# A change to a kernel

A Trainium2 kernel in raw Bass. Each change is traced through the code before it is run; then its result is given, and at the end why.

## The inputs

From the reference program:

~~~python
kernel_name = 'mk_adj_ffn_d1_adj_r2_6b087c'
~~~

The reference program's inputs, by name, type and shape:

~~~text
x: float32 [128, 64, 256]
adj: float32 [128, 64, 64]
L0_gnn_Wq: float32 [256, 256]
L0_gnn_bq: float32 [256]
L0_gnn_Wk: float32 [256, 256]
L0_gnn_bk: float32 [256]
L0_gnn_Wv: float32 [256, 256]
L0_gnn_bv: float32 [256]
L0_gnn_Wo: float32 [256, 256]
L0_gnn_bo: float32 [256]
L0_ffn_Wg: float32 [256, 8]
L0_ffn_W1: float32 [8, 256, 256]
L0_ffn_b1: float32 [8, 256]
L0_ffn_W2: float32 [8, 256, 256]
L0_ffn_b2: float32 [8, 256]
L0_ffn_gamma: float32 [8, 256]
L0_ffn_beta: float32 [8, 256]
~~~

## The kernel

This version passes the check below. Parts that the changes do not touch are left out, as marked.

~~~python
from contextlib import ExitStack
import concourse.bass as bass
from concourse import mybir
F32 = mybir.dt.float32
BF16 = mybir.dt.bfloat16
I32 = mybir.dt.int32
U32 = mybir.dt.uint32
ALU = mybir.AluOpType
ACT = mybir.ActivationFunctionType
AX_X = mybir.AxisListType.X
P = 128
EPS = 1e-5
def gnn_moe_layer_kernel(nc, x, adj, Wq, bq, Wk, bk, Wv, bv, Wo, bo, Wg, W1, b1, W2, b2, gamma, beta, out):
    B, S, D = x.shape
# ... lines 15 to 17 left out
    E, _, F = W1.shape
    T = B * S
    KC = D // P
    BJ = 4
    BT = BJ * P
    NBLK = T // BT
    NT = T // P
    R = 4
    GPT = P // S
    GT = 256
    GS = GT // P
    K = 2
# ... lines 30 to 33 left out
    NG = (K * T - GT) // GT + E
# ... lines 35 to 39 left out
    outt = out.rearrange("b s d -> (b s) d").rearrange("(i j p) d -> i p j d", j=BJ, p=P)
# ... lines 41 to 43 left out
    with ExitStack() as ctx:
        def sb(name, shape, dt=F32):
            return ctx.enter_context(nc.sbuf_tensor(name, shape, dt))
        def sem(name):
            return ctx.enter_context(nc.semaphore(name))
        bank = [ctx.enter_context(nc.psum_tensor(f"bank{n}", [P, 512], F32)) for n in range(8)]
        SBK = bank[0:4]
        W0, W1b, W2b = bank[4], bank[5], bank[7]
        RB = bank[6]
        ident = sb("ident", [P, P])
# ... lines 54 to 59 left out
        cols = sb("cols", [P, 22])
# ... lines 61 to 67 left out
        we = sb("we", [P, E, 4, 256])
        b2B = sb("b2B", [P, E, D])
        gaB = sb("gaB", [P, E, D])
        beB = sb("beB", [P, E, D])
        gates = sb("gates", [P, NT, K])
        x2 = sb("x2", [P, NT, D])
# ... lines 74 to 76 left out
        xT = sb("xT", [P, KC, BT])
        qT = sb("qT", [P, KC, BT])
        kT = sb("kT", [P, KC, BT])
        vb = sb("vb", [P, BJ * GPT, R, 2, Dh])
# ... lines 81 to 83 left out
        pT = sb("pT", [P, R, BT])
# ... lines 85 to 107 left out
        gd = sb("gd", [P, BJ])
        gx = sb("gx", [P, BJ])
# ... lines 110 to 119 left out
        gexp = sb("gexp", [1, NG])
        gprev = sb("gprev", [1, NG])
        tabf = sb("tabf", [1, 2, NG])
        tab = sb("tab", [1, 2, NG], I32)
        padf = sb("padf", [1, E])
# ... lines 125 to 130 stand in the diff
        yva = sb("yva", [P, GS])
# ... lines 132 to 138 stand in the diff
        consts = sem("consts")
        dconst = sem("dconst")
        wo_perm = sem("wo_perm")
# ... lines 142 to 158 left out
        qk_done = sem("qk_done")
        v_ps = sem("v_ps")
        v_done = sem("v_done")
        s_ps = sem("s_ps")
# ... lines 163 to 170 left out
        pT_done = sem("pT_done")
        c_ps = sem("c_ps")
        c_done = sem("c_done")
        o_ps = sem("o_ps")
        res_done = sem("res_done")
# ... lines 176 to 178 left out
        h_done = sem("h_done")
# ... lines 180 to 183 left out
        gd_done = sem("gd_done")
        gx_done = sem("gx_done")
        dst_done = sem("dst_done")
        ids_done = sem("ids_done")
        scattered = sem("scattered")
        cnt_ps = sem("cnt_ps")
# ... lines 190 to 196 stand in the diff
        m_done = sem("m_done")
        y_ps = sem("y_ps")
        yb = sem("yb")
        y_read = sem("y_read")
# ... lines 201 to 227 stand in the diff
        block = ctx.enter_context(nc.Block())
        SETUP_LOADS = 4 + 3 + KC + 2
        EXPERT_LOADS = 4 + 3
# ... lines 231 to 234 left out
        def _(sp):
            def load(dst_, src_):
                sp.dma_start(dst_, src_).then_inc(setup_in, 16)
# ... lines 238 to 262 left out
            with sp.Fori(1, NBLK) as i:
# ... lines 264 to 267 left out
                sp.dma_start(adjs[:, :, :], adjt[bass.ds(i, 1)].rearrange("o p j d -> (o p) j d")).then_inc(adj_in, 16)
            sp.wait_ge(tab_done, 1)
            sp.wait_ge(scattered, 16 * BJ * K * NBLK)
            sp.wait_ge(pads_out, 32)
            for e in range(E):
                at = sp.value_load(padi[0:1, e:e + 1], min_val=e * CAP, max_val=e * CAP + T)
                sp.dma_start(rows[bass.ds(at, GT), :], rows[PAD0 + (E + e) * GT:PAD0 + (E + e + 1) * GT, :]).then_inc(pads_out, 16)
            sp.wait_ge(pads_out, 32 + 16 * E)
            def load_group(g, b):
                at = sp.value_load(tab[0:1, 0, bass.ds(g, 1)], min_val=0, max_val=PAD0 + (E - 1) * GT)
# ... lines 278 to 284 stand in the diff
            with sp.Fori(0, (NG - 3) // 2) as m:
# ... lines 286 to 307 stand in the diff
            def const(ins):
                ins.then_inc(consts, 1)
            const(pool.memset(ident[:, :], 0.0))
# ... lines 311 to 326 left out
            def x_plus_bo(i):
                wait_apart(pool, x_in, 16 * i + 16)
                pool.tensor_tensor(x2[:, bass.ds(i * BJ, BJ), :], xin[:, :, :],
                                   boB[:, :].unsqueeze(1).to_broadcast([P, BJ, D]), ALU.add).then_inc(xbo_done, 1)
# ... lines 331 to 340 left out
            def carry(i):
                if not isinstance(i, int) or i > 0:
                    wait_apart(pool, scattered, 16 * BJ * K * i)
                pool.tensor_copy(row[:, :, :, D:D + 1].bitcast(I32).rearrange("p j k o -> p j (k o)"),
                                 ids[:, bass.ds(i * BJ, BJ), :]).then_inc(ids_done, 1)
            def scatter(i):
# ... lines 347 to 349 left out
                wait_apart(pool, row2_done, i + 1)
                for j in range(BJ):
                    for k in range(K):
# ... lines 353 to 361 stand in the diff
                    scale_mask(i + 1)
                if not first:
                    carry(i - 1)
# ... lines 365 to 406 stand in the diff
            dve.memset(onesf[:, :], 1.0).then_inc(dconst, 1)
            dve.memset(one8[:, :], 1.0).then_inc(dconst, 1)
            dve.memset(run[:, :], 0.0).then_inc(dconst, 1)
# ... lines 410 to 412 left out
            for f in range(KC):
                for c in range(KC):
                    o = smf[:, (f * KC + c) * P:(f * KC + c + 1) * P].rearrange("p (r hh d) -> p r hh d", r=2, hh=2)
                    ins = dve.tensor_copy(o, wo_nat[:, f, c])
# ... lines 417 to 422 left out
            def layernorm(n, src, which, s, out_, done):
# ... lines 424 to 438 left out
                dve.tensor_scalar(tmp[:, :], tmp[:, :], -0.5, 1.5, ALU.mult, ALU.add).then_inc(s, 1)
                dve.wait_ge(s, LN * n + 5)
                dve.tensor_tensor(rstd[:, :], tmp[:, :], rs0[:, :], ALU.mult).then_inc(s, 1)
                dve.wait_ge(s, LN * n + 6)
                for j in range(BJ):
                    ins = dve.tensor_scalar(out_(j), src(j), mv[:, j, 0:1], rstd[:, j:j + 1], ALU.subtract, ALU.mult)
                ins.then_inc(done, 1)
            def ln1(i):
                if not isinstance(i, int) or i > 0:
                    dve.wait_ge(xT_ps, KC * i)
# ... lines 449 to 461 stand in the diff
                layernorm(i, lambda j: x2[:, bass.ds(i * BJ + j, 1), :].rearrange("p o d -> p (o d)"), lambda n: LN2_AT(n),
                          ln2_s, lambda j: row[:, j, 0, 0:D], row_done)
            def mask_and_max(i):
                dve.wait_ge(adj_scaled, i + 1)
                dve.wait_ge(s_ps, i + 1)
                for r in range(R):
                    a = adjs[:, :, :].unsqueeze(2).to_broadcast([P, BJ, 2, S])
                    dve.tensor_tensor(sm[:, r, :].rearrange("p (j h k) -> p j h k", j=BJ, h=2),
                                      SBK[r][:, :].rearrange("p (j h k) -> p j h k", j=BJ, h=2), a, ALU.mult).then_inc(masked, 1)
# ... lines 471 to 473 left out
            def prob_sums(i):
                for r in range(R):
                    dve.wait_ge(exp_done, R * i + r + 1)
                    dve.tensor_reduce(sums[:, r, :], sm[:, r, :].rearrange("p (a k) -> p a k", k=S), AX_X, ALU.add).then_inc(sum_s, 1)
                    dve.wait_ge(sum_s, R * i + r + 1)
                    dve.reciprocal(sums[:, r, :], sums[:, r, :]).then_inc(rsum_done, 1)
# ... lines 480 to 501 left out
            def route_b(i):
# ... lines 503 to 524 left out
                dve.tensor_copy(gates[:, bass.ds(i * BJ, BJ), 0:1].rearrange("p j o -> p (j o)"), gs[:, :]).then_inc(rt, 1)
                dve.tensor_tensor(gates[:, bass.ds(i * BJ, BJ), 1:2].rearrange("p j o -> p (j o)"), gx[:, :], gs[:, :], ALU.mult).then_inc(rt, 1)
            def residual(i):
                for jj in range(2):
                    dve.wait_ge(xbo_done, i + 1)
                    dve.wait_ge(o_ps, 2 * i + jj + 1)
                    v = x2[:, bass.ds(i * BJ + 2 * jj, 2), :].rearrange("p j d -> p (j d)")
# ... lines 532 to 553 stand in the diff
            def t(ins):
                tn[0] += 1
                ins.then_inc(tb, 1)
# ... lines 557 to 571 left out
            t(dve.tensor_scalar(tabf[:, 0, :], gexp[:, :], float(CAPG), None, ALU.mult))
            t(dve.tensor_tensor(tabf[:, 0, :], tabf[:, 0, :], gprev[:, :], ALU.subtract))
            t(dve.tensor_tensor(tabf[:, 0, :], tabf[:, 0, :], iota_g[:, :], ALU.add))
# ... lines 575 to 618 stand in the diff
                    for j in range(BJ):
                        v = x2[:, bass.ds(i * BJ + j, 1), :].rearrange("p o d -> p (o d)")
                        g = gates[:, bass.ds(i * BJ + j, 1), k:k + 1].rearrange("p o k -> p (o k)")
                        ins = dve.scalar_tensor_tensor(v, rbuf[b][k][:, j, :], g, v, ALU.mult, ALU.add)
                    if k == 0:
# ... lines 624 to 632 stand in the diff
            def copy(o, i_, sem_):
                act.activation(o, i_, ACT.Copy).then_inc(sem_, 1)
            act.wait_ge(su_pe, 1)
            copy(cols[:, :], W0[:, 0:22], su_act)
# ... lines 637 to 641 left out
            def rsqrt_start(n):
                act.wait_ge(var_done, n + 1)
                act.activation(lnv[:, :], var[:, :], ACT.Ln).then_inc(lnv_done, 1)
                act.wait_ge(lnv_done, n + 1)
                act.activation(rs0[:, :], lnv[:, :], ACT.Exp, scale=-0.5).then_inc(rs0_done, 1)
# ... lines 647 to 657 left out
            def v_copies(i):
                for jj in range(2):
                    act.wait_ge(v_ps, 2 * i + jj + 1)
                    for g in range(GPT):
                        for hh in range(2):
                            src = (W1b, W2b)[jj][S * g:S * g + S, :].rearrange("p (j h r d) -> p j h r d", j=2, h=2, r=R)[:, :, hh]
                            o = vb[S * hh:S * hh + S, :, :, hh, :].rearrange("p (j g) r d -> p j g r d", g=GPT)[:, 2 * jj:2 * jj + 2, g]
                            ins = act.activation(o, src, ACT.Copy)
                    ins.then_inc(v_done, 1)
            def h_copies(i):
# ... lines 668 to 747 stand in the diff
            pe.wait_ge(setup_in, 16 * SETUP_LOADS)
            pe.transpose(W0[:, 0:22], small_rows[:, :], ident[0:22, 0:22]).then_inc(su_pe, 1)
            for n in range(4):
# ... lines 751 to 753 left out
                for c in range(KC):
                    for f in range(KC):
                        mm = pe.transpose(SBK[n][:, c * D + f * P:c * D + (f + 1) * P], nat[:, f, c * P:(c + 1) * P], ident[:, :])
# ... lines 757 to 762 left out
            pe.matmul(W1b[:, 0:D], onesf[:, :], boB[0:1, :], start=False, stop=True).then_inc(su_pe, 1)
            pe.wait_ge(su_act, 6)
            def x_transposes(i):
                pe.wait_ge(xn_done, i + 1)
                for c in range(KC):
# ... lines 768 to 784 stand in the diff
                    for c in range(KC):
                        mm = pe.matmul((W1b, W2b, W0, W1b)[m][:, :], (wqT, wkT)[m // 2][:, c, (m % 2) * P:(m % 2 + 1) * P],
                                       xT[:, c, :], start=(c == 0), stop=(c == KC - 1))
                    mm.then_inc(qk_ps, 1)
            def v(i):
# ... lines 790 to 795 stand in the diff
                        t0 = (2 * jj + j) * P
                        for c in range(KC):
                            mm = pe.matmul((W1b, W2b)[jj][:, j * D:(j + 1) * D], xT[:, c, t0:t0 + P], wvT[:, c, :],
                                           start=(c == 0), stop=(c == KC - 1))
                    mm.then_inc(v_ps, 1)
            def scores(i):
                pe.wait_ge(qk_done, 4 * i + 4)
                if not isinstance(i, int) or i > 0:
                    pe.wait_ge(pT_done, R * i)
                for j in range(BJ):
                    for g in range(GPT):
                        t0 = j * P + g * S
                        for hh in range(2):
                            for r in range(R):
                                mm = pe.matmul(SBK[r][S * g:S * g + S, (2 * j + hh) * S:(2 * j + hh + 1) * S],
# ... lines 811 to 819 stand in the diff
            def logits(i):
                pe.wait_ge(h_done, KC * i + KC)
                for j in range(BJ):
                    for c in range(KC):
                        mm = pe.matmul(RB[:, j * E:(j + 1) * E], hT2[:, c, j * P:(j + 1) * P], wg[:, c, :],
                                       start=(c == 0), stop=(c == KC - 1))
                mm.then_inc(lg_ps, 1)
# ... lines 827 to 836 left out
            def prob_transposes(i):
                for r in range(R):
                    pe.wait_ge(prob_done, R * i + r + 1)
# ... lines 840 to 862 stand in the diff
                    if jj == 1:
                        if last:
                            pe.wait_ge(h_done, KC * i)
                        else:
                            pe.wait_ge(v_done, 2 * i + 3)
                    for j in range(2):
                        t0 = (2 * jj + j) * P
                        for c in range(KC):
                            mm = pe.matmul((W0, W1b)[jj][:, j * D:(j + 1) * D], cT[:, c, t0:t0 + P], woT[:, c, :],
# ... lines 872 to 888 stand in the diff
            x_transposes(0)
            qk(0)
            v(0)
            body(0, True, False)
# ... lines 893 to 938 stand in the diff
def kernel(**inputs):
    import numpy as _np
# ... lines 941 to 945 left out
    for name in _INS:
        a = _np.ascontiguousarray(inputs[name])
        arrays[f"in_{name}_dram"] = a
        args.append(nc.dram_tensor(f"in_{name}_dram", a.shape, _mybir.dt.from_np(a.dtype), kind="ExternalInput").ap())
    for i, (shape, dtype) in enumerate(_OUTS):
        dt = _mybir.dt.from_np(_np.dtype(dtype))
        args.append(nc.dram_tensor(f"out_{i}_dram", shape, dt, kind="ExternalOutput").ap())
# ... lines 953 to 956 left out
~~~

## The check

Each version is built for the chip and then run in the instruction-level simulator with its race detector on. The run must end, and the outputs must be finite and agree with the reference within bounds. A version can fail by a data race, a semaphore race, a deadlock, NaN or inf, wrong values, a read of memory that it has not written, or a refusal by the build. The simulator fills memory that was never written with NaN and refuses most reads of bytes that still belong to an earlier tile.

## Change 1, to the kernel above

~~~diff
--- before.py
+++ after.py
@@ -125,6 +125,7 @@
         padi = sb("padi", [1, E], I32)
         pad_ids = sb("pad_ids", [P, 2 * E, GS, CARRY], I32)
         zrow = sb("zrow", [P, D])
+        places_kept = sb("places_kept", [P, NG, GS], I32)
         yidx = [sb("yidx0", [P, GS], I32), sb("yidx1", [P, GS], I32)]
         yst = sb("yst", [P, GS, 6])
         ymv = sb("ymv", [P, GS, 2])
@@ -132,7 +133,7 @@
         yln = sb("yln", [P, GS])
         yr0 = sb("yr0", [P, GS])
         ytm = sb("ytm", [P, GS])
-        yrs = sb("yrs", [P, GS])
+        yrs = [sb("yrs0", [P, GS]), sb("yrs1", [P, GS])]
         setup_in = sem("setup_in")
         experts_in = sem("experts_in")
         pads_out = sem("pads_out")
@@ -190,7 +191,7 @@
         tb = sem("tb")
         tab_done = sem("tab_done")
         g_in = [sem("g_in0"), sem("g_in1")]
-        w_cur = sem("w_cur")
+        w_cur = [sem("w1_cur"), sem("w2_cur")]
         gT_ps = sem("gT_ps")
         gT_done = sem("gT_done")
         m_ps = sem("m_ps")
@@ -201,27 +202,33 @@
         yvar = sem("yvar")
         ylnv = sem("ylnv")
         yrs0 = sem("yrs0")
-        yn_done = sem("yn_done")
+        yrs_done = sem("yrs_done")
+        ys_done = sem("ys_done")
+        kept = sem("kept")
         yidx_done = sem("yidx_done")
-        yg_done = sem("yg_done")
         yo_done = sem("yo_done")
-        y_out = sem("y_out")
-        r_in = [sem("r_in0"), sem("r_in1")]
+        y_out = [sem("y_out0"), sem("y_out1")]
+        r_in = [sem(f"r_in{b}") for b in range(4)]
         f_s = sem("f_s")
         f_done = sem("f_done")
         o_out = sem("o_out")
-        wc = [vb[:, :, :, :, :].rearrange("p a b c d -> p (a b c d)")[:, 0:1024].rearrange("p (k f) -> p k f", k=4),
-              vb[:, :, :, :, :].rearrange("p a b c d -> p (a b c d)")[:, 1024:2048].rearrange("p (k f) -> p k f", k=4)]
+        vbf = vb[:, :, :, :, :].rearrange("p a b c d -> p (a b c d)")
+        wc = [[vbf[:, 1024 * l + 512 * b:1024 * l + 512 * b + 512].rearrange("p (k f) -> p k f", k=2) for b in range(2)]
+              for l in range(2)]
         smf = sm[:, :, :].rearrange("p a b -> p (a b)")
         pTf = pT[:, :, :].rearrange("p a b -> p (a b)")
         gin = [smf[:, 0:GS * ROW].rearrange("p (s w) -> p s w", s=GS),
                smf[:, 1024:1024 + GS * ROW].rearrange("p (s w) -> p s w", s=GS)]
-        gT = xT[:, :, 0:GT]
-        mT = qT[:, :, 0:GT]
+        gT = [xT[:, :, 0:GT], xT[:, :, GT:2 * GT]]
+        mT = [qT[:, :, 0:GT], qT[:, :, GT:2 * GT]]
+        GTB, MB, YB = SBK[0:2], SBK[2:4], (W0, W1b)
         ybuf = [kT[:, 0, :].rearrange("p (s d) -> p s d", s=GS), kT[:, 1, :].rearrange("p (s d) -> p s d", s=GS)]
         yout = [pTf[:, 0:512].rearrange("p (s d) -> p s d", s=GS), pTf[:, 512:1024].rearrange("p (s d) -> p s d", s=GS)]
+        NR = 4
         rbuf = [[xin, xn], [cT[:, :, :].rearrange("p a (b d) -> p (a b) d", d=D),
                             hT2[:, :, :].rearrange("p a (b d) -> p (a b) d", d=D)]]
+        for flat in (smf, pTf):
+            rbuf.append([flat[:, 1024 * k:1024 * k + 1024].rearrange("p (j d) -> p j d", d=D) for k in range(K)])
         def wait_apart(eng, sem_, value):
             eng.wait_ge(sem_, value)
             eng.sem_inc(waits_passed, 1)
@@ -278,7 +285,7 @@
                 sp.dma_start(gin[b], rows[bass.ds(at, GT), :].rearrange("(s p) w -> p s w", p=P)).then_inc(g_in[b], 16)
             def next_group(g, n, b):
                 sp.wait_ge(gT_ps, n)
-                sp.wait_ge(yidx_done, n)
+                sp.wait_ge(kept, n)
                 load_group(g, b)
             load_group(0, 0)
             load_group(1, 1)
@@ -286,22 +293,17 @@
                 next_group(2 * m + 2, 2 * m + 1, 0)
                 next_group(2 * m + 3, 2 * m + 2, 1)
             next_group(NG - 1, NG - 2, 0)
-            sp.wait_ge(y_out, GS * 16 * NG)
+            for b in range(2):
+                sp.wait_ge(y_out[b], 16 * GS * ((NG + 1 - b) // 2))
             def load_results(i, b):
                 for k in range(K):
                     sp.dma_start(rbuf[b][k][:, :, :], res_t[k][bass.ds(i, 1)].rearrange("o p j d -> (o p) j d")).then_inc(r_in[b], 16)
-            load_results(0, 0)
-            load_results(1, 1)
-            with sp.Fori(0, NBLK // 2 - 1) as m:
-                for b in range(2):
-                    sp.wait_ge(f_done, 2 * m + b + 1)
-                    sp.dma_start(outt[bass.ds(2 * m + b, 1)].rearrange("o p j d -> (o p) j d"),
-                                 x2[:, bass.ds((2 * m + b) * BJ, BJ), :]).then_inc(o_out, 16)
-                    load_results(2 * m + b + 2, b)
-            for i in range(NBLK - 2, NBLK):
-                sp.wait_ge(f_done, i + 1)
-                sp.dma_start(outt[i], x2[:, i * BJ:(i + 1) * BJ, :]).then_inc(o_out, 16)
-            sp.wait_ge(o_out, 16 * NBLK)
+            for b in range(NR):
+                load_results(b, b)
+            with sp.Fori(0, NBLK // NR - 1) as m:
+                for b in range(NR):
+                    sp.wait_ge(f_done, NR * m + b + 1)
+                    load_results(NR * m + b + NR, b)
             sp.wait_ge(pads_out, 32 + 16 * E)
         @block.gpsimd
         def _(pool):
@@ -353,9 +355,7 @@
                         n = j * K + k
                         pool.indirect_dma_start(rows, bass.IndirectOffsetOnAxis(dst[:, n:n + 1], 0), row[:, j, k, :], None,
                                                 bounds_check=PAD0 - 1, oob_is_err=False).then_inc(scattered, 16)
-            def body(i, first, last):
-                if not last:
-                    x_plus_bo(i + 1)
+            def body(i, first=False, more=True, last=False):
                 sub_max(i)
                 if not last:
                     wait_apart(pool, masked, R * i + R)
@@ -365,42 +365,50 @@
                 normalise(i)
                 if not first:
                     scatter(i - 1)
+                if more:
+                    x_plus_bo(i + 2)
             pool.wait_ge(consts, NCONST)
             scale_mask(0)
             pool.wait_ge(su_act, SU_BO)
             x_plus_bo(0)
-            body(0, True, False)
-            with pool.Fori(1, NBLK - 1) as i:
-                body(i, False, False)
-            body(NBLK - 1, False, True)
+            x_plus_bo(1)
+            body(0, first=True)
+            with pool.Fori(1, NBLK - 2) as i:
+                body(i)
+            body(NBLK - 2, more=False)
+            body(NBLK - 1, more=False, last=True)
             carry(NBLK - 1)
             scatter(NBLK - 1)
-            def take_places(n, nb, b, used=True):
+            def keep_places(n, nb, b):
                 wait_apart(pool, g_in[b], 16 * nb + 16)
-                if used:
-                    wait_apart(pool, y_out, 16 * GS * (n - 1))
-                pool.tensor_copy(yidx[b][:, :], gin[b][:, :, D:D + 1].bitcast(I32).rearrange("p s o -> p (s o)")).then_inc(yidx_done, 1)
+                pool.tensor_copy(places_kept[:, bass.ds(n, 1), :].rearrange("p o s -> p (o s)"),
+                                 gin[b][:, :, D:D + 1].bitcast(I32).rearrange("p s o -> p (s o)")).then_inc(kept, 1)
             def finish(n, b):
-                pool.wait_ge(tab_done, 1)
                 e = pool.value_load(tab[0:1, 1, bass.ds(n, 1)], min_val=0, max_val=E - 1)
-                wait_apart(pool, yn_done, n + 1)
-                pool.tensor_tensor(yout[b], yout[b], gaB[:, bass.ds(e, 1), :].to_broadcast([P, GS, D]), ALU.mult).then_inc(yg_done, 1)
-                wait_apart(pool, yg_done, n + 1)
+                wait_apart(pool, kept, n + 1)
+                wait_apart(pool, ys_done, n + 1)
+                pool.tensor_copy(yidx[b][:, :], places_kept[:, bass.ds(n, 1), :].rearrange("p o s -> p (o s)")).then_inc(yidx_done, 1)
                 pool.tensor_tensor(yout[b], yout[b], beB[:, bass.ds(e, 1), :].to_broadcast([P, GS, D]), ALU.add).then_inc(yo_done, 1)
                 wait_apart(pool, yo_done, n + 1)
                 wait_apart(pool, yidx_done, n + 1)
                 for s in range(GS):
                     pool.indirect_dma_start(results, bass.IndirectOffsetOnAxis(yidx[b][:, s:s + 1], 0), yout[b][:, s, :], None,
-                                            bounds_check=K * T + 2 * E * GT - 1, oob_is_err=False).then_inc(y_out, 16)
+                                            bounds_check=K * T + 2 * E * GT - 1, oob_is_err=False).then_inc(y_out[b], 16)
             wait_apart(pool, scattered, 16 * BJ * K * NBLK)
-            take_places(0, 0, 0, used=False)
-            with pool.Fori(0, (NG - 1) // 2) as m:
-                take_places(2 * m + 1, m, 1)
-                finish(2 * m, 0)
-                take_places(2 * m + 2, m + 1, 0)
+            pool.wait_ge(tab_done, 1)
+            for n in range(4):
+                keep_places(n, n // 2, n % 2)
+            keep_places(4, 2, 0)
+            finish(0, 0)
+            with pool.Fori(0, (NG - 5) // 2) as m:
+                keep_places(2 * m + 5, m + 2, 1)
                 finish(2 * m + 1, 1)
-            finish(NG - 1, 0)
-            pool.wait_ge(y_out, 16 * GS * NG)
+                keep_places(2 * m + 6, m + 3, 0)
+                finish(2 * m + 2, 0)
+            for n in range(NG - 4, NG):
+                finish(n, n % 2)
+            for b in range(2):
+                pool.wait_ge(y_out[b], 16 * GS * ((NG + 1 - b) // 2))
         @block.vector
         def _(dve):
             dve.memset(vb[:, :, :, :, :].rearrange("p a b c d -> p (a b c d)"), 0.0).then_inc(dconst, 1)
@@ -449,13 +457,9 @@
                 wait_apart(dve, x_in, 16 * i + 16)
                 layernorm(i, lambda j: xin[:, j, :], lambda n: LN1_AT(n), ln1_s, lambda j: xn[:, j, :], xn_done)
             def LN1_AT(n):
-                if isinstance(n, int):
-                    return 1 if n == 0 else 2 * n
-                return 2 * n
+                return n + 1 if isinstance(n, int) and n < 2 else 2 * n - 1
             def LN2_AT(n):
-                if isinstance(n, int) and n == NBLK - 1:
-                    return 2 * NBLK
-                return 2 * n + 3
+                return NBLK + n + 1 if isinstance(n, int) and n >= NBLK - 2 else 2 * n + 4
             def ln2(i):
                 if not isinstance(i, int) or i > 0:
                     wait_apart(dve, scattered, 16 * BJ * K * i)
@@ -532,22 +536,23 @@
                     ins = dve.tensor_tensor(v, (W0, W1b)[jj][:, :], v, ALU.add)
                     ins.then_inc(res_done, 1)
                 wait_apart(dve, res_done, 2 * i + 2)
-            def body(i, first, last):
-                if not last:
-                    ln1(i + 1)
+            def body(i, first=False, more=True):
                 mask_and_max(i)
+                prob_sums(i)
+                if more:
+                    ln1(i + 2)
                 if not first:
                     route_a(i - 1)
-                prob_sums(i)
-                if not first:
                     route_b(i - 1)
                 residual(i)
                 ln2(i)
             ln1(0)
-            body(0, True, False)
-            with dve.Fori(1, NBLK - 1) as i:
-                body(i, False, False)
-            body(NBLK - 1, False, True)
+            ln1(1)
+            body(0, first=True)
+            with dve.Fori(1, NBLK - 2) as i:
+                body(i)
+            body(NBLK - 2, more=False)
+            body(NBLK - 1, more=False)
             route_a(NBLK - 1)
             route_b(NBLK - 1)
             tn = [0]
@@ -575,44 +580,42 @@
             t(dve.tensor_scalar(tabf[:, 0, :], tabf[:, 0, :], float(GT), None, ALU.mult))
             t(dve.tensor_scalar(tabf[:, 1, :], gexp[:, :], float(E - 1), None, ALU.min))
             dve.tensor_copy(tab[:, :, :], tabf[:, :, :]).then_inc(tab_done, 1)
-            YS = 9
-            def group(n, b, used=True):
+            def group(n, b):
                 e = dve.value_load(tab[0:1, 1, bass.ds(n, 1)], min_val=0, max_val=E - 1)
+                if not isinstance(n, int) or n > 1:
+                    dve.wait_ge(ys_done, n - 1)
                 dve.wait_ge(y_ps, n + 1)
-                dve.tensor_tensor(ybuf[b], RB[:, :].rearrange("p (s d) -> p s d", s=GS),
+                dve.tensor_tensor(ybuf[b], YB[b][:, :].rearrange("p (s d) -> p s d", s=GS),
                                   b2B[:, bass.ds(e, 1), :].to_broadcast([P, GS, D]), ALU.add).then_inc(y_read, 1)
                 wait_apart(dve, y_read, n + 1)
                 for q in range(GS):
                     ins = dve.bn_stats(yst[:, q, :], ybuf[b][:, q, :])
                 ins.then_inc(yb, 1)
-                wait_apart(dve, yb, 6 * n + 1)
+                wait_apart(dve, yb, YS * n + 1)
                 for q in range(GS):
                     ins = dve.bn_aggr(ymv[:, q, :], yst[:, q, :])
                 ins.then_inc(yb, 1)
-                dve.wait_ge(yb, 6 * n + 2)
+                dve.wait_ge(yb, YS * n + 2)
                 dve.tensor_scalar(yva[:, :], ymv[:, :, 1], EPS, None, ALU.add).then_inc(yvar, 1)
+                for q in range(GS):
+                    dve.scalar_tensor_tensor(ybuf[b][:, q, :], ybuf[b][:, q, :], ymv[:, q, 0:1],
+                                             gaB[:, bass.ds(e, 1), :].rearrange("p o d -> p (o d)"), ALU.subtract, ALU.mult)
                 dve.wait_ge(yrs0, n + 1)
                 dve.tensor_tensor(ytm[:, :], yva[:, :], yr0[:, :], ALU.mult).then_inc(yb, 1)
-                dve.wait_ge(yb, 6 * n + 3)
+                dve.wait_ge(yb, YS * n + 3)
                 dve.tensor_tensor(ytm[:, :], ytm[:, :], yr0[:, :], ALU.mult).then_inc(yb, 1)
-                dve.wait_ge(yb, 6 * n + 4)
+                dve.wait_ge(yb, YS * n + 4)
                 dve.tensor_scalar(ytm[:, :], ytm[:, :], -0.5, 1.5, ALU.mult, ALU.add).then_inc(yb, 1)
-                dve.wait_ge(yb, 6 * n + 5)
-                dve.tensor_tensor(yrs[:, :], ytm[:, :], yr0[:, :], ALU.mult).then_inc(yb, 1)
-                dve.wait_ge(yb, 6 * n + 6)
-                if used:
-                    dve.wait_ge(y_out, 16 * GS * (n - 1))
-                for q in range(GS):
-                    ins = dve.tensor_scalar(yout[b][:, q, :], ybuf[b][:, q, :], ymv[:, q, 0:1], yrs[:, q:q + 1], ALU.subtract, ALU.mult)
-                ins.then_inc(yn_done, 1)
+                dve.wait_ge(yb, YS * n + 5)
+                dve.tensor_tensor(yrs[b][:, :], ytm[:, :], yr0[:, :], ALU.mult).then_inc(yrs_done, 1)
+            YS = 5
             dve.wait_ge(tab_done, 1)
             dve.wait_ge(experts_in, 16 * EXPERT_LOADS)
-            group(0, 0, used=False)
-            group(1, 1, used=False)
-            with dve.Fori(1, (NG - 1) // 2) as m:
-                group(2 * m, 0)
-                group(2 * m + 1, 1)
-            group(NG - 1, 0)
+            for n in range(3):
+                group(n, n % 2)
+            with dve.Fori(0, (NG - 3) // 2) as m:
+                group(2 * m + 3, 1)
+                group(2 * m + 4, 0)
             def combine(i, nb, b):
                 dve.wait_ge(r_in[b], 16 * K * (nb + 1))
                 for k in range(K):
@@ -624,9 +627,9 @@
                         ins.then_inc(f_s, 1)
                         dve.wait_ge(f_s, i + 1)
                 ins.then_inc(f_done, 1)
-            with dve.Fori(0, NBLK // 2) as m:
-                combine(2 * m, m, 0)
-                combine(2 * m + 1, m, 1)
+            with dve.Fori(0, NBLK // NR) as m:
+                for b in range(NR):
+                    combine(NR * m + b, m, b)
         @block.scalar
         def _(act):
             nc.scalar.preload_act_table_set("natural_log_exp_and_others")
@@ -668,80 +671,114 @@
                 for c in range(KC):
                     act.wait_ge(h_ps, KC * i + c + 1)
                     copy(hT2[:, c, :], (W0, W1b)[c][:, :], h_done)
-            def body(i, first, last):
-                if not last:
-                    rsqrt_start(2 * i + 1)
-                if not first:
-                    h_copies(i - 1)
+            def body(i, first=False, more=True, last=False):
                 if not last:
                     x_copies(i + 1)
                 for r in range(R):
                     if not last:
+                        if r == 0:
+                            act.wait_ge(s_ps, i + 1)
                         qk_copy(i + 1, r)
                     exps(i, r)
                 if not first:
-                    act.wait_ge(gd_done, i)
-                    act.activation(gx[:, :], gd[:, :], ACT.Exp).then_inc(gx_done, 1)
+                    h_copies(i - 1)
                 for r in range(R):
                     act.wait_ge(pT_ps, R * i + r + 1)
                     copy(pT[:, r, :], SBK[r][:, :], pT_done)
+                if more:
+                    rsqrt_start(2 * i + 2)
+                if not first:
+                    act.wait_ge(gd_done, i)
+                    act.activation(gx[:, :], gd[:, :], ACT.Exp).then_inc(gx_done, 1)
                 for c in range(KC):
                     act.wait_ge(c_ps, KC * i + c + 1)
                     copy(cT[:, c, :], (W2b, W0)[c][:, :], c_done)
                 if not last:
                     v_copies(i + 1)
-                rsqrt_start(2 * i + 2 if not last else 2 * i + 1)
+                rsqrt_start(2 * i + 3 if more else NBLK + i)
                 act.wait_ge(row_done, i + 1)
                 act.activation(row[:, :, 1, 0:D], row[:, :, 0, 0:D], ACT.Copy).then_inc(row2_done, 1)
             rsqrt_start(0)
             act.wait_ge(dconst, 5)
             x_copies(0)
+            rsqrt_start(1)
             for m in range(4):
                 qk_copy(0, m)
             v_copies(0)
-            body(0, True, False)
-            with act.Fori(1, NBLK - 1) as i:
-                body(i, False, False)
-            body(NBLK - 1, False, True)
+            body(0, first=True)
+            with act.Fori(1, NBLK - 2) as i:
+                body(i)
+            body(NBLK - 2, more=False)
+            body(NBLK - 1, more=False, last=True)
             h_copies(NBLK - 1)
             act.wait_ge(gd_done, NBLK)
             act.activation(gx[:, :], gd[:, :], ACT.Exp).then_inc(gx_done, 1)
-            def weights(n, b, used=True):
-                e = act.value_load(tab[0:1, 1, bass.ds(n, 1)], min_val=0, max_val=E - 1)
-                if used:
-                    act.wait_ge(y_ps, n - 1)
-                act.activation(wc[b], we[:, bass.ds(e, 1), :, :].rearrange("p o k f -> p (o k) f"), ACT.Copy).then_inc(w_cur, 1)
-            def g_copy(n):
+            def expert_of(n):
+                return act.value_load(tab[0:1, 1, bass.ds(n, 1)], min_val=0, max_val=E - 1)
+            def weights(e, layer, b):
+                act.activation(wc[layer][b], we[:, bass.ds(e, 1), 2 * layer:2 * layer + 2, :].rearrange("p o k f -> p (o k) f"),
+                               ACT.Copy).then_inc(w_cur[layer], 1)
+            def g_copy(n, b):
                 act.wait_ge(gT_ps, n + 1)
-                act.activation(gT, W0[:, :].rearrange("p (k t) -> p k t", k=KC), ACT.Copy).then_inc(gT_done, 1)
-            def hidden(n):
-                e = act.value_load(tab[0:1, 1, bass.ds(n, 1)], min_val=0, max_val=E - 1)
+                act.activation(gT[b], GTB[b][:, :].rearrange("p (k t) -> p k t", k=KC), ACT.Copy).then_inc(gT_done, 1)
+            def hidden(n, e, b):
+                act.wait_ge(m_ps, n + 1)
                 for c in range(2):
-                    act.wait_ge(m_ps, 2 * n + c + 1)
-                    act.activation(mT[:, c, :], (W1b, W2b)[c][:, 0:GT], ACT.Relu, bias=cols[:, bass.ds(e * 2 + c, 1)]).then_inc(m_done, 1)
+                    act.activation(mT[b][:, c, :], MB[b][:, c * GT:(c + 1) * GT], ACT.Relu,
+                                   bias=cols[:, bass.ds(e * 2 + c, 1)]).then_inc(m_done, 1)
             def y_rsqrt(n):
                 act.wait_ge(yvar, n + 1)
                 act.activation(yln[:, :], yva[:, :], ACT.Ln).then_inc(ylnv, 1)
                 act.wait_ge(ylnv, n + 1)
                 act.activation(yr0[:, :], yln[:, :], ACT.Exp, scale=-0.5).then_inc(yrs0, 1)
-            def step(n, b, more=True):
-                g_copy(n + 1)
-                if more:
-                    weights(n + 2, b)
-                hidden(n + 1)
-                y_rsqrt(n)
+            def y_scale(n, nb, b):
+                act.wait_ge(yrs_done, n + 1)
+                if not isinstance(nb, int) or nb > 0:
+                    act.wait_ge(y_out[b], 16 * GS * nb)
+                for q in range(GS):
+                    ins = act.activation(yout[b][:, q, :], ybuf[b][:, q, :], ACT.Copy, scale=yrs[b][:, q:q + 1])
+                ins.then_inc(ys_done, 1)
+            def step(n, nb, b):
+                if not isinstance(n, int) or n < NG - 2:
+                    act.wait_ge(m_ps, n + 1)
+                    g_copy(n + 2, b)
+                if not isinstance(n, int) or n > 1:
+                    y_scale(n - 2, nb, b)
+                if not isinstance(n, int) or n < NG - 2:
+                    weights(expert_of(n + 2), 0, b)
+                if not isinstance(n, int) or n < NG - 1:
+                    e = expert_of(n + 1)
+                    if not isinstance(n, int) or n > 0:
+                        act.wait_ge(y_ps, n)
+                    weights(e, 1, 1 - b)
+                    hidden(n + 1, e, 1 - b)
+                if not isinstance(n, int) or n > 0:
+                    y_rsqrt(n - 1)
             act.wait_ge(tab_done, 1)
             act.wait_ge(experts_in, 16 * EXPERT_LOADS)
-            weights(0, 0, used=False)
-            weights(1, 1, used=False)
-            g_copy(0)
-            hidden(0)
-            with act.Fori(0, (NG - 3) // 2) as m:
-                step(2 * m, 0)
-                step(2 * m + 1, 1)
-            step(NG - 3, 0)
-            step(NG - 2, 1, more=False)
+            e0 = expert_of(0)
+            weights(e0, 0, 0)
+            weights(expert_of(1), 0, 1)
+            weights(e0, 1, 0)
+            g_copy(0, 0)
+            g_copy(1, 1)
+            hidden(0, e0, 0)
+            for n in range(4):
+                step(n, 0, n % 2)
+            step(4, 1, 0)
+            with act.Fori(0, (NG - 7) // 2) as m:
+                step(2 * m + 5, m + 1, 1)
+                step(2 * m + 6, m + 2, 0)
+            step(NG - 2, (NG - 4) // 2, 1)
+            step(NG - 1, (NG - 3) // 2, 0)
+            y_scale(NG - 2, (NG - 2) // 2, 1)
             y_rsqrt(NG - 1)
+            y_scale(NG - 1, (NG - 1) // 2, 0)
+            with act.Fori(0, NBLK) as i:
+                act.wait_ge(f_done, i + 1)
+                act.dma_start(outt[bass.ds(i, 1)].rearrange("o p j d -> (o p) j d"),
+                              x2[:, bass.ds(i * BJ, BJ), :]).then_inc(o_out, 16)
+            act.wait_ge(o_out, 16 * NBLK)
         @block.tensor
         def _(pe):
             pe.wait_ge(consts, NCONST)
@@ -768,17 +805,17 @@
                     if not isinstance(i, int) or i > 0:
                         if c == 0:
                             pe.wait_ge(v_done, 2 * i)
-                        elif not isinstance(i, int):
-                            pe.wait_ge(h_done, KC * (i - 2) + 1)
+                        elif isinstance(i, int) and i == 1:
+                            pe.wait_ge(qk_done, 3)
                         else:
-                            pe.wait_ge(qk_done, 3)
+                            pe.wait_ge(res_done, 2 * (i - 2) + 1)
                     for j in range(BJ):
                         mm = pe.transpose((W2b, W0)[c][:, j * P:(j + 1) * P], xn[:, j, c * P:(c + 1) * P], ident[:, :])
                     mm.then_inc(xT_ps, 1)
             def qk(i):
                 pe.wait_ge(xT_done, KC * i + KC)
                 if not isinstance(i, int) or i > 1:
-                    pe.wait_ge(h_done, KC * (i - 2) + 2)
+                    pe.wait_ge(res_done, 2 * (i - 1))
                 for m in range(4):
                     if m == 3:
                         pe.wait_ge(qk_done, 4 * i + 1)
@@ -790,6 +827,8 @@
                 for jj in range(2):
                     if jj == 0:
                         pe.wait_ge(qk_done, 4 * i + 4)
+                        if not isinstance(i, int) or i > 1:
+                            pe.wait_ge(h_done, KC * (i - 1))
                     elif not isinstance(i, int) or i > 0:
                         pe.wait_ge(c_done, KC * (i - 1) + 1)
                     for j in range(2):
@@ -811,9 +850,11 @@
                                                qT[Dh * r:Dh * r + Dh, hh, t0:t0 + S], kT[Dh * r:Dh * r + Dh, hh, t0:t0 + S],
                                                start=True, stop=True)
                 mm.then_inc(s_ps, 1)
-            def row_transposes(i):
+            def row_transposes(i, last=False):
                 pe.wait_ge(row_done, i + 1)
                 for c in range(KC):
+                    if not last:
+                        pe.wait_ge(qk_done, 4 * (i + 2) + 3 + c)
                     for j in range(BJ):
                         mm = pe.transpose((W0, W1b)[c][:, j * P:(j + 1) * P], row[:, j, 0, c * P:(c + 1) * P], ident[:, :])
                     mm.then_inc(h_ps, 1)
@@ -840,23 +881,24 @@
                     for j in range(BJ):
                         mm = pe.transpose(SBK[r][:, j * P:(j + 1) * P], sm[:, r, j * P:(j + 1) * P], ident[:, :])
                     mm.then_inc(pT_ps, 1)
-            def context(i, last):
-                for c in range(KC):
-                    pe.wait_ge(pT_done, R * i + 2 * c + 2)
-                    if c == 0:
-                        pe.wait_ge(v_done, 2 * i + 2)
+            def context(i, c, first, last):
+                pe.wait_ge(pT_done, R * i + 2 * c + 2)
+                if c == 0:
+                    pe.wait_ge(v_done, 2 * i + 2)
                     if not last:
-                        pe.wait_ge(qk_done, 4 * i + 4 + 2 + c)
-                    elif c == 1:
-                        pe.wait_ge(h_done, KC * (i - 1) + 1)
-                    for j in range(BJ):
-                        for g in range(GPT):
-                            t0 = j * P + g * S
-                            for r2 in range(2):
-                                mm = pe.matmul((W2b, W0)[c][S * r2:S * r2 + S, t0:t0 + S],
-                                               vb[:, 2 * j + g, 2 * c + r2, :, :].rearrange("p h d -> p (h d)"),
-                                               pT[:, 2 * c + r2, t0:t0 + S], start=True, stop=True)
-                    mm.then_inc(c_ps, 1)
+                        pe.wait_ge(qk_done, 4 * i + 4 + 2)
+                elif first:
+                    pe.wait_ge(qk_done, 4 * i + 4 + 3)
+                else:
+                    pe.wait_ge(h_done, KC * (i - 1) + 1)
+                for j in range(BJ):
+                    for g in range(GPT):
+                        t0 = j * P + g * S
+                        for r2 in range(2):
+                            mm = pe.matmul((W2b, W0)[c][S * r2:S * r2 + S, t0:t0 + S],
+                                           vb[:, 2 * j + g, 2 * c + r2, :, :].rearrange("p h d -> p (h d)"),
+                                           pT[:, 2 * c + r2, t0:t0 + S], start=True, stop=True)
+                mm.then_inc(c_ps, 1)
             def output(i, last):
                 pe.wait_ge(c_done, KC * i + KC)
                 for jj in range(2):
@@ -872,17 +914,20 @@
                                            start=(c == 0), stop=(c == KC - 1))
                     mm.then_inc(o_ps, 1)
             def body(i, first, last):
-                scores(i)
-                if not first:
-                    row_transposes(i - 1)
-                    logits(i - 1)
                 if not last:
                     x_transposes(i + 1)
+                scores(i)
+                if not last:
                     qk(i + 1)
                 if not first:
+                    row_transposes(i - 1, last)
+                prob_transposes(i)
+                if not first:
+                    logits(i - 1)
+                context(i, 0, first, last)
+                context(i, 1, first, last)
+                if not first:
                     places(i - 1)
-                prob_transposes(i)
-                context(i, last)
                 if not last:
                     v(i + 1)
                 output(i, last)
@@ -893,46 +938,57 @@
             with pe.Fori(1, NBLK - 1) as i:
                 body(i, False, False)
             body(NBLK - 1, False, True)
-            row_transposes(NBLK - 1)
+            row_transposes(NBLK - 1, last=True)
             logits(NBLK - 1)
             places(NBLK - 1)
             pe.wait_ge(rt, RT * NBLK)
             pe.matmul(RB[:, 0:E], ones[:, :], runb[:, :], start=True, stop=True).then_inc(cnt_ps, 1)
+            def late(n, first):
+                return not isinstance(n, int) or n >= first
             def group_transposes(n, nb, b):
                 pe.wait_ge(g_in[b], 16 * (nb + 1))
-                if not isinstance(n, int) or n > 0:
-                    pe.wait_ge(gT_done, n)
+                if late(n, 2):
+                    pe.wait_ge(gT_done, n - 1)
                 for c in range(KC):
                     for s in range(GS):
-                        mm = pe.transpose(W0[:, c * GT + s * P:c * GT + (s + 1) * P], gin[b][:, s, c * P:(c + 1) * P], ident[:, :])
+                        mm = pe.transpose(GTB[b][:, c * GT + s * P:c * GT + (s + 1) * P], gin[b][:, s, c * P:(c + 1) * P], ident[:, :])
                 mm.then_inc(gT_ps, 1)
             def layer1(n, b):
                 pe.wait_ge(gT_done, n + 1)
-                pe.wait_ge(w_cur, n + 1)
-                if not isinstance(n, int) or n > 0:
-                    pe.wait_ge(m_done, 2 * n)
+                pe.wait_ge(w_cur[0], n + 1)
+                if late(n, 2):
+                    pe.wait_ge(m_done, 2 * (n - 1))
                 for m in range(2):
                     for c in range(KC):
-                        mm = pe.matmul((W1b, W2b)[m][:, 0:GT], wc[b][:, c, m * P:(m + 1) * P], gT[:, c, :], start=(c == 0), stop=(c == KC - 1))
-                    mm.then_inc(m_ps, 1)
+                        mm = pe.matmul(MB[b][:, m * GT:(m + 1) * GT], wc[0][b][:, c, m * P:(m + 1) * P], gT[b][:, c, :],
+                                       start=(c == 0), stop=(c == KC - 1))
+                mm.then_inc(m_ps, 1)
             def layer2(n, b):
                 pe.wait_ge(m_done, 2 * n + 2)
-                if not isinstance(n, int) or n > 0:
-                    pe.wait_ge(y_read, n)
+                pe.wait_ge(w_cur[1], n + 1)
+                if late(n, 2):
+                    pe.wait_ge(y_read, n - 1)
                 for s in range(GS):
                     for c in range(2):
-                        mm = pe.matmul(RB[:, s * D:(s + 1) * D], mT[:, c, s * P:(s + 1) * P], wc[b][:, 2 + c, :], start=(c == 0), stop=(c == 1))
+                        mm = pe.matmul(YB[b][:, s * D:(s + 1) * D], mT[b][:, c, s * P:(s + 1) * P], wc[1][b][:, c, :],
+                                       start=(c == 0), stop=(c == 1))
                 mm.then_inc(y_ps, 1)
             def step(n, nb, b):
-                group_transposes(n + 1, nb, 1 - b)
+                if not isinstance(n, int) or n < NG - 2:
+                    group_transposes(n + 2, nb, b)
+                if not isinstance(n, int) or n < NG - 1:
+                    layer1(n + 1, 1 - b)
                 layer2(n, b)
-                layer1(n + 1, 1 - b)
             group_transposes(0, 0, 0)
+            group_transposes(1, 0, 1)
             layer1(0, 0)
-            with pe.Fori(0, (NG - 1) // 2) as m:
-                step(2 * m, m, 0)
-                step(2 * m + 1, m + 1, 1)
-            layer2(NG - 1, 0)
+            for n in range(3):
+                step(n, n // 2 + 1, n % 2)
+            with pe.Fori(0, (NG - 5) // 2) as m:
+                step(2 * m + 3, m + 2, 1)
+                step(2 * m + 4, m + 3, 0)
+            step(NG - 2, 0, 1)
+            step(NG - 1, 0, 0)
 _INS = ["x", "adj", "L0_gnn_Wq", "L0_gnn_bq", "L0_gnn_Wk", "L0_gnn_bk", "L0_gnn_Wv", "L0_gnn_bv", "L0_gnn_Wo", "L0_gnn_bo",
         "L0_ffn_Wg", "L0_ffn_W1", "L0_ffn_b1", "L0_ffn_W2", "L0_ffn_b2", "L0_ffn_gamma", "L0_ffn_beta"]
 _OUTS = [((128, 64, 256), "float32")]
~~~

### Trace

1. The hunks in order.
 - New SBUF: `places_kept` [P,NG,GS] int32, and `yrs` becomes two buffers.
 - Semaphores: `w_cur` splits by layer and `y_out` by parity. `r_in` grows to four. `yrs_done`, `ys_done` and `kept` replace `yn_done` and `yg_done`.
 - Aliases: `wc` becomes four quarters of `vb`; `gT`/`mT` double inside xT/qT. PSUM becomes `GTB`=SBK[0:2], `MB`=SBK[2:4], `YB`=(W0,W1b). `rbuf` gains sm and pT.
 - SP: the `kept` wait, split final waits, four-deep result loads, no output stores.
 - Pool: `x_plus_bo(i+2)`, `keep_places`, `finish`.
 - DVE: `ln1(i+2)`, new LN indices, `group` with gamma, `combine` by four.
 - ACT: reordered body, layered weights, `y_scale`, output stores.
 - PE: reordered body and a three-stage expert pipeline.

2. Sizes. T=8192, NBLK=16 and GS=2. cols has 22 columns and `cols[e*2+c]` is its use; E=8 fits this, giving NG=63+8=71, odd as the loops need. SBUF grows by 71*2*4+8=576 bytes. The total cannot be formed. `vb` holds 4*2*4*2*32=2048 floats, exactly the four 512 quarters. sm and pT hold 2048 each, two halves of 1024 for `rbuf`.

3. LN numbering. DVE order is ln1(0), ln1(1), ln1(2), ln2(0), ln1(3), ln2(1), and so on. `LN1_AT` gives 1, 2, 3, 5. `LN2_AT(0)`=4, (1)=6, (13)=30. Then ln2(14)=16+14+1=31 and ln2(15)=32. ln1(15) is 29, run in body(13). ACT's `rsqrt_start` order is 0, 1, then 2i+2 and 2i+3 for i=0..13 (2..29), then 30 and 31. The sequences agree.

4. Can ln1(i+2) starve? SP loads x(i) before adjs(i) in an iteration; its waits there are left out. x(2) comes after adjs(1), which plausibly needs masks of block 0. `mask_and_max(0)` precedes ln1(2), so that is met. `x_plus_bo(1)` also precedes body(0). ln1(i+2) waits xT_ps 2(i+2), from `x_transposes(i+1)`, now first in PE body(i). No cycle shows.

5. PSUM W0 in a middle block i=5.
 - x_transposes(6) c=1 waits res_done 2*4+1=9, the read of output(4) jj=0.
 - qk(6) m=2 follows xT_done.
 - row_transposes(4) waits qk_done 4*6+3=27, the m=2 copy.
 - context(5,1) waits h_done 9, the c=0 copy of block 4.
 - output(5) waits c_done 12.
 Each writer is held behind the prior reader. At block 0, x_transposes(1) uses qk_done 3 and context uses qk_done 7, both right.

6. W1b at i=5. qk(6) waits res_done 10, and m=3 waits qk_done 25. row_transposes c=1 waits qk_done 28. v(6) waits h_done 2*5=10. output jj=1 waits v_done 13. In the last block, row_transposes(14) has no extra wait, but row_done 15 follows residual(14), which read both banks. W2b: x_transposes waits v_done 12, context waits qk_done 26, v jj=1 waits c_done 11. Bank conflicts do not arise.

7. Does the attention phase cycle? ACT body(i) waits for gd only after the pT copies. Logits(i-1) on PE needs prob_transposes(i) and h_copies(i-1), both earlier. context(i) needs pT_done, v_done, qk_done and h_done, none from gx. Then places, v and output follow. DVE ln2(i) waits on scatter(i-1), which follows route_b(i-1). RB's logits(i) overwrite comes after row_done i+1, hence after route_b(i-1). The lines of places and route_b are left out.

8. Group pipeline, PE. Transposes: 0, 1, then n+2 for n=0..2 and n=3..68 (33 trips), reaching 70. For n=2m+3, group 2m+5 waits 16(m+3), its load ordinal. `gT_done` n-1 frees GTB[b]. layer1(n) waits m_done 2(n-1), so hidden(n-2) is done. layer2(n) waits y_read n-1, so group n-2 has been read. Both halves of an MB bank complete before the single m_ps. The halves use `start` one after the other, so the Trainium skill's rule about two open accumulation groups in a bank is not violated.

9. ACT buffers. g_copy(n+2) and weights(n+2,0) overwrite parity b after m_ps n+1. weights(n+1,1) and hidden(n+1) overwrite after y_ps n, the layer2(n-1) reader. Steps run 0..4, 5..68 (32 trips), 69 and 70. y_scale nb: group 2→1, 2m+3→m+1, 67→33, 68→34, 69→34, 70→35. All equal the earlier stores on that parity.

10. Are `y_out` waits ambiguous? finish(n+2) needs ys_done n+3, which follows ACT's wait on all 32*nb of that parity, so two groups never fly on one semaphore. This respects the Trainium skill's warning on DMAs sharing a semaphore. The same chain protects `yidx[b]` and `yout[b]`. Finals: 36 even and 35 odd groups, matching `(NG+1-b)//2`.

11. keep/finish on Pool: keeps 0..4, then 5..70; finishes 0, 1..66, 67..70. Could keep(n+4) before finish(n) block? Load n+4 needs gT_ps n+3 (PE step n) and kept n+3. PE step n needs g_copy(n), from ACT step n-2, whose y_scale(n-4) needs finish(n-6) at most. It advances.

12. DVE group: yb increments five times and the waits are 5n+1..5n+5. `yrs[b]` and `ybuf[b]` are guarded by ys_done n-1. The gamma operation reads `ymv` after yb 5n+2, and yrs_done comes from a later DVE instruction, so ybuf is complete for ACT. yvar→yrs0 is served by y_rsqrt(n) in ACT step n+1, before y_scale(n) in step n+2. Groups run 0..2 and 3..70. The arithmetic is (y-mean)*gamma*rstd+beta, unchanged in value. ACT `Copy` with a [P,1] `scale` is an operand the Trainium skill allows.

13. Combine. Loads 0..3 come after both y_out finals, so sm, pT, xin, xn, cT and hT2 are idle through that chain. Three trips load 4..15 after f_done 1..12; DVE waits 32(m+1) on r_in[b]. ACT stores block i after f_done i+1, and 16*16 on o_out closes.

14. A tensor `yrs0` now shares its text with semaphore `yrs0`, and ACT makes more `value_load` calls. Nothing printed shows either refused; both remain small build risks.

15. No fault was found. The riskiest access is y_scale writing `yout[b]` over an outgoing scatter; `act.wait_ge(y_out[b], 16 * GS * nb)` closes it. Forecast: the version passes, with residual risk in omitted waits and build limits.

Verdict before the run: it passes the check (chance of passing: 80 in 100).

### Result

The version passed the check.

## Why change 1 passed

A near version failed with a semaphore race:

~~~text
SemaphoreRace: Activation (I-3021) waits for semaphore $175 y_out >= 32, which can be met by Pool (I-767) (incremented it to 16), Pool (I-770) (incremented it to 32) and also by Pool (I-838) (incremented it to 48), Pool (I-841) (incremented it to 64): on hardware the wait may pass after either.
~~~

From that version to this one (the hunks that bear on the fault; 10 others are left out):

~~~diff
--- before.py
+++ after.py
@@ -208,5 +208,5 @@
         yidx_done = sem("yidx_done")
         yo_done = sem("yo_done")
-        y_out = sem("y_out")
+        y_out = [sem("y_out0"), sem("y_out1")]
         r_in = [sem(f"r_in{b}") for b in range(4)]
         f_s = sem("f_s")
@@ -294,5 +294,6 @@
                 next_group(2 * m + 3, 2 * m + 2, 1)
             next_group(NG - 1, NG - 2, 0)
-            sp.wait_ge(y_out, GS * 16 * NG)
+            for b in range(2):
+                sp.wait_ge(y_out[b], 16 * GS * ((NG + 1 - b) // 2))
             def load_results(i, b):
                 for k in range(K):
@@ -393,5 +394,5 @@
                 for s in range(GS):
                     pool.indirect_dma_start(results, bass.IndirectOffsetOnAxis(yidx[b][:, s:s + 1], 0), yout[b][:, s, :], None,
-                                            bounds_check=K * T + 2 * E * GT - 1, oob_is_err=False).then_inc(y_out, 16)
+                                            bounds_check=K * T + 2 * E * GT - 1, oob_is_err=False).then_inc(y_out[b], 16)
             wait_apart(pool, scattered, 16 * BJ * K * NBLK)
             pool.wait_ge(tab_done, 1)
@@ -407,5 +408,6 @@
             for n in range(NG - 4, NG):
                 finish(n, n % 2)
-            pool.wait_ge(y_out, 16 * GS * NG)
+            for b in range(2):
+                pool.wait_ge(y_out[b], 16 * GS * ((NG + 1 - b) // 2))
         @block.vector
         def _(dve):
@@ -729,17 +732,17 @@
                 act.wait_ge(ylnv, n + 1)
                 act.activation(yr0[:, :], yln[:, :], ACT.Exp, scale=-0.5).then_inc(yrs0, 1)
-            def y_scale(n, b):
+            def y_scale(n, nb, b):
                 act.wait_ge(yrs_done, n + 1)
-                if not isinstance(n, int) or n > 1:
-                    act.wait_ge(y_out, 16 * GS * (n - 1))
+                if not isinstance(nb, int) or nb > 0:
+                    act.wait_ge(y_out[b], 16 * GS * nb)
                 for q in range(GS):
                     ins = act.activation(yout[b][:, q, :], ybuf[b][:, q, :], ACT.Copy, scale=yrs[b][:, q:q + 1])
                 ins.then_inc(ys_done, 1)
-            def step(n, b):
+            def step(n, nb, b):
                 if not isinstance(n, int) or n < NG - 2:
                     act.wait_ge(m_ps, n + 1)
                     g_copy(n + 2, b)
                 if not isinstance(n, int) or n > 1:
-                    y_scale(n - 2, b)
+                    y_scale(n - 2, nb, b)
                 if not isinstance(n, int) or n < NG - 2:
                     weights(expert_of(n + 2), 0, b)
@@ -761,14 +764,15 @@
             g_copy(1, 1)
             hidden(0, e0, 0)
-            for n in range(3):
-                step(n, n % 2)
-            with act.Fori(0, (NG - 5) // 2) as m:
-                step(2 * m + 3, 1)
-                step(2 * m + 4, 0)
-            step(NG - 2, 1)
-            step(NG - 1, 0)
-            y_scale(NG - 2, 1)
+            for n in range(4):
+                step(n, 0, n % 2)
+            step(4, 1, 0)
+            with act.Fori(0, (NG - 7) // 2) as m:
+                step(2 * m + 5, m + 1, 1)
+                step(2 * m + 6, m + 2, 0)
+            step(NG - 2, (NG - 4) // 2, 1)
+            step(NG - 1, (NG - 3) // 2, 0)
+            y_scale(NG - 2, (NG - 2) // 2, 1)
             y_rsqrt(NG - 1)
-            y_scale(NG - 1, 0)
+            y_scale(NG - 1, (NG - 1) // 2, 0)
             with act.Fori(0, NBLK) as i:
                 act.wait_ge(f_done, i + 1)
~~~

The easiest place to break is the reuse of `yout[b]`: ACT's `y_scale` overwrites it while earlier Pool scatters may still be reading it.

In the near version both parities incremented one `y_out`. `y_scale(2)` waited for 16 * 2 * (2 - 1) = 32, meant as "group 0's two scatters have landed". `y_scale(1)` had no `y_out` wait, so `finish(1)` could issue while group 0's scatters were in flight. The message says so: the wait >= 32 can be met by increments to 16 and 32 (I-767, I-770, likely `finish(0)`) or to 48 and 64 (I-838, I-841, likely `finish(1)`).

Here `then_inc(y_out[b], 16)` and `act.wait_ge(y_out[b], 16 * GS * nb)` split the count. `finish(n + 2)` needs `ys_done` n + 3, which ACT gives only after that wait, so a semaphore carries one group's scatters at a time.

The kernel before the change kept a single `y_out` safely. `take_places(n + 1)` on Pool waited for 32n before `finish(n)` issued, so groups did not overlap. Only the last, `finish(NG - 1)`, had no such wait in front of it, and the waits that followed it were for the full count 16 * GS * NG, which needs every scatter.

The rule comes from the message, and the Trainium skill's DMA page agrees: one semaphore per in-flight slot.

On a chip. No chip run of this version is shown, and a pass in the simulator leaves that open.

The trace in hindsight. The forecast was right. Step 10 decided it, with the counts in step 9: group 2 has nb 1, group 67 has 33, groups 68 and 69 have 34, group 70 has 35, and the final waits cover 36 even and 35 odd groups. All recount correctly. Step 4 says "plausibly" about SP waits that are left out. Step 7 leaves the lines of places and `route_b` unseen, and step 2 forms no space total. The result settles, for the build and the simulator, the shared name `yrs0`, the extra `value_load` calls, the space and those left-out waits.

To carry over. When a change lets scatters from two alternating buffers be in flight together, check that each buffer's reuse wait counts a semaphore only that buffer's scatters increment, and that the next increments on it are ordered after the wait or after the increments that the wait counts.
